# Two GroupNorm self-attention layers with residuals on four images

A Trainium2 kernel in raw Bass, and a series of changes to it. Each change is traced through the code, then its result is given.

The kernel runs two attention layers on four images of 256 tokens and 64 channels: a four-head layer with an output projection, then a single-head layer, each after a group normalisation and each with a residual. The host puts the channels on the partitions; every engine has one unrolled queue of small functions, and named semaphores are the only order between queues. Group statistics go through `spread` and a matmul (`hop`) into `hop_tile`, inside `bank_y`, and the vector and Pool queues turn them into a scale and a shift. Operands are split into a high and a low F32R part; scores, transposed scores and second-layer outputs rotate through four PSUM banks (`ring`), projections through two (`proj`), and `wait_bank` holds a matmul until the bank's last reader is done. Most constants are filled by Pool memsets that count up `const_ready`, and the sync queue stores `res` image by image.

## The inputs

The reference program's inputs, by name, type and shape:

~~~text
x: float32 [4, 16, 16, 64]
L0_conv_gn_scale: float32 [64]
L0_conv_gn_bias: float32 [64]
L0_conv_w_qkv: float32 [64, 192]
L0_conv_w_out: float32 [64, 64]
L0_conv_b_out: float32 [64]
L1_conv_gamma: float32 [64]
L1_conv_beta: float32 [64]
L1_conv_Wq: float32 [64, 64]
L1_conv_bq: float32 [64]
L1_conv_Wk: float32 [64, 64]
L1_conv_bk: float32 [64]
L1_conv_Wv: float32 [64, 64]
L1_conv_bv: float32 [64]
L1_conv_Wp: float32 [64, 64]
L1_conv_bp: float32 [64]
~~~

## The kernel

This version passes the check below.

~~~python
from contextlib import ExitStack
import numpy as np
import concourse.bass as bass
from concourse import mybir
F32 = mybir.dt.float32
F32R = mybir.dt.float32r
ALU = mybir.AluOpType
ACT = mybir.ActivationFunctionType
AX_X = mybir.AxisListType.X
B, N, C = 4, 256, 64
HALF = 128
HEADS = 4
HD = C // HEADS
PAIRS = HEADS // 2
GROUPS = 8
SCALE = float(C) ** -0.5
EPS0, EPS1 = 1e-5, 1e-3
HW = 32
RING = 4
PROJ = 2
LO1_POOL = 3
_cols = {}
_width = [0]
def _place(*names_and_widths):
    for name, width in names_and_widths:
        _cols[name] = (_width[0], _width[0] + width)
        _width[0] += width
    return _width[0]
BN = 6
MEMBERS = C // GROUPS
HOPW = MEMBERS * BN
END_A = _place(("group", 128), ("vec", 16), ("member", HOPW))
END_B = _place(("qkv0", 3 * C), ("ksub", 128))
WIDTH = _place(("qk1", 2 * C), ("eye2", C), ("v1t", 2 * C), ("p1", C), ("bp", C), ("out0", C))
V_SCALE0, V_BIAS0, V_SCALE1, V_BIAS1, V_BQ, V_BK, V_BV, V_QMASK = range(8)
def _tiles(text):
    return tuple((name, *map(int, numbers)) for name, *numbers in (word.split(".") for word in text.split()))
RING_TILES = _tiles("""
    S.0.0 S.0.1 S.0.2 S.0.3 T.0.0 T.0.1 T.0.2 T.0.3 S.1.0 S.1.1 S.1.2 T.1.0 T.1.1 S.1.3
    T.1.2 S.2.0 T.1.3 S.2.1 S.2.2 T.2.0 S.2.3 T.2.1 T.2.2 S.3.0 T.2.3 S.3.1 S.3.2 T.3.0 T.3.1 S.3.3
    T.3.2 T.3.3 S1.0 S1.1 T1.0 T1.1 S1.2 PV1.0 PV1.1 T1.2 S1.3.0 S1.3.1 PV1.2 T1.3.0 T1.3.1 PV1.3.0
    PV1.3.1""")
PROJ_TILES = _tiles("""
    K.0 Q.0 WV K.1 Q.1 V.0 Q.2 K.2 V.1 Q.3 K.3 V.2 V.3 Q1.0 K1.0 Q1.1 K1.1 VN.0 VN.1 Q1.2 K1.2 VN.2
    Q1.3 K1.3 VN.3""")
def tokens(dram):
    return dram.rearrange("b h w c -> b (h w) c").rearrange("b (p t) c -> p b (t c)", t=2)
def build(nc, x, params, out):
    with ExitStack() as ctx:
        def sb(name, shape, dt=F32):
            return ctx.enter_context(nc.sbuf_tensor(name, shape, dt))
        def sem(name):
            return ctx.enter_context(nc.semaphore(name))
        par = sb("par", [128, WIDTH])
        def P(name):
            a, z = _cols[name]
            return par[:, a:z]
        def V(i, rows=C):
            a = _cols["vec"][0] + i
            return par[0:rows, a:a + 1]
        def wide0(i):
            return P("qkv0")[:, i * C:(i + 1) * C].rearrange("p (m h d) -> p m h d", m=PAIRS, h=2).unsqueeze(3).broadcast_to(
                [128, PAIRS, 2, 4, HD])
        def wide1():
            return P("qk1").rearrange("p (i c) -> p i c", i=2).unsqueeze(2).broadcast_to([128, 2, 2, C])
        xin = sb("xin", [C, B, N])
        wqk_h, wqk_l = (sb(n, [128, 2, PAIRS, 2, 4, HD], F32R) for n in ("wqk_h", "wqk_l"))
        wv0_h, wv0_l = sb("wv0_h", [128, C], F32R), sb("wv0_l", [128, C], F32R)
        w1_h, w1_l = sb("w1_h", [128, 2, 2, C], F32R), sb("w1_l", [128, 2, 2, C], F32R)
        wvn_h = sb("wvn_h", [128, 3, C], F32R)
        wvp_l = sb("wvp_l", [128, C], F32R)
        ident = sb("ident", [128, 128], F32R)
        ksub = sb("ksub", [128, 128], F32R)
        row = sb("row", [C, C])
        row_s = sb("row_s", [C, C], F32R)
        share = sb("share", [C, 128])
        share_r = sb("share_r", [C, 128], F32R)
        idle = sb("idle", [128, 128], mybir.dt.bfloat16)
        eye = sb("eye", [128, 128])
        warm = sb("warm", [128, 1])
        half = sb("half", [C, B])
        bn = sb("bn", [C, 2, B, 6])
        mv = sb("mv", [C, 2, B, 2])
        spread = sb("spread", [128, 2, B, MEMBERS, BN])
        nmean = sb("nmean", [C, 2, B])
        rstd = sb("rstd", [C, 2, B])
        sc = sb("sc", [C, 2, B])
        tb = sb("tb", [C, 2, B])
        xn0 = sb("xn0", [C, B, N])
        xs0 = sb("xs0", [128, B, N], F32R)
        qs = sb("qs", [128, B, PAIRS, N], F32R)
        ks = sb("ks", [128, B, PAIRS, N], F32R)
        v0 = sb("v0", [128, B, 2, HEADS, HW])
        nmax = sb("nmax", [128, B, HEADS, 2], F32R)
        pt = sb("pt", [128, B, HEADS, 2, N])
        ot = sb("ot", [128, B, N])
        rden = sb("rden", [128, B, 8])
        rn = sb("rn", [128, B, 8, 32])
        rt = sb("rt", [128, B, N])
        xn1 = sb("xn1", [C, B, N])
        xs1 = sb("xs1", [128, B, N], F32R)
        qs1 = sb("qs1", [128, B, N], F32R)
        kh1, kl1 = sb("kh1", [128, B, N], F32R), sb("kl1", [128, B, N], F32R)
        vn = sb("vn", [128, B, 2, 2, C + 1])
        nmax1 = sb("nmax1", [128, B, 2], F32R)
        pt1 = sb("pt1", [128, B, 2, N])
        rden1 = sb("rden1", [128, B, 2])
        res = sb("res", [128, B, 2, C])
        ring = [ctx.enter_context(nc.psum_tensor(f"ring{i}", [128, 2, N], F32)) for i in range(RING)]
        proj = [ctx.enter_context(nc.psum_tensor(f"proj{i}", [128, 512], F32)) for i in range(PROJ)]
        bank_y = ctx.enter_context(nc.psum_tensor("bank_y", [128, 512], F32))
        bank_o = ctx.enter_context(nc.psum_tensor("bank_o", [128, 512], F32))
        HOP = N
        x_in = [sem(f"x_in{i}") for i in range(2)]
        a_in, b_in, c_in = sem("a_in"), sem("b_in"), sem("c_in")
        out_sent = sem("out_sent")
        const_ready = sem("const_ready")
        spread_zero = sem("spread_zero")
        idle_ready, eye_zero, eye_ready = sem("idle_ready"), sem("eye_zero"), sem("eye_ready")
        split_consts = sem("split_consts")
        w0_hi, wq_lo, wk_lo, wv_lo = sem("w0_hi"), sem("wq_lo"), sem("wk_lo"), sem("wv_lo")
        w1_hi, w1_lo = sem("w1_hi"), sem("w1_lo")
        wvp_made, wvp_hi, wvp_ready = sem("wvp_made"), sem("wvp_hi"), sem("wvp_ready")
        spread_ready, spread_hop, nmean_ready = sem("spread_ready"), sem("spread_hop"), sem("nmean_ready")
        var_ready, rstd_ready = sem("var_ready"), sem("rstd_ready")
        sc_ready, tb_ready = sem("sc_ready"), sem("tb_ready")
        xn_ready, xhi_ready = sem("xn_ready"), sem("xhi_ready")
        xs_ready0, xs_ready = sem("xs_ready0"), sem("xs_ready")
        q_made, k_made, k_less, v_made = sem("q_made"), sem("k_made"), sem("k_less"), sem("v_made")
        q_hi, k_hi = sem("q_hi"), sem("k_hi")
        q_ready, k_ready, v_ready = sem("q_ready"), sem("k_ready"), sem("v_ready")
        s_made, s_max = sem("s_made"), sem("s_max")
        t_made, exp_done = sem("t_made"), sem("exp_done")
        pv_made, y_made = sem("pv_made"), sem("y_made")
        ot_ready, rden_ready, rn_ready, rt_ready = sem("ot_ready"), sem("rden_ready"), sem("rn_ready"), sem("rt_ready")
        xn1_ready, xhi1_ready, xs1_ready = sem("xn1_ready"), sem("xhi1_ready"), sem("xs1_ready")
        xs1_early = sem("xs1_early")
        q1_made, k1_made, vn_made = sem("q1_made"), sem("k1_made"), sem("vn_made")
        q1_hi, k1_hi, vn_ready = sem("q1_hi"), sem("k1_hi"), sem("vn_ready")
        q1_ready, k1_ready = sem("q1_ready"), sem("k1_ready")
        s1_made, s1_max = sem("s1_made"), sem("s1_max")
        t1_made, exp1_done, pv1_made = sem("t1_made"), sem("exp1_done"), sem("pv1_made")
        res_ready = sem("res_ready")
        dve_step = sem("dve_step")
        read_by = {"S": s_max, "T": exp_done, "S1": s1_max, "T1": exp1_done,
                   "WV": wvp_ready, "Q": q_ready, "K": k_ready, "V": v_ready, "Q1": q1_ready,
                   "K1": k1_ready, "VN": vn_ready, "PV1": res_ready}
        def bank(*tile):
            if tile in RING_TILES:
                return ring[RING_TILES.index(tile) % RING]
            return proj[PROJ_TILES.index(tile) % PROJ]
        def wait_bank(pe, tiles, *tile):
            before = tiles.index(tile) - (RING if tiles is RING_TILES else PROJ)
            if before >= 0:
                name, image, part = (*tiles[before], 0, 0)[:3]
                pe.wait_ge(read_by[name], (HEADS * image if name in ("S", "T") else image) + part + 1)
        def nth(b, half=0):
            return b + half + 1
        def token_tiles(t):
            return slice(t * HALF, (t + 1) * HALF)
        def o1_tile(b, *half):
            tiles = 2 - len(half)
            return bank("PV1", b, *half)[:, 0, 0:tiles * (C + 1)].rearrange("p (t c) -> p t c", t=tiles)
        CHAINS = [(0, 0, 1), (0, 1, B)] + [(1, b, b + 1) for b in range(B)]
        CHAINS0 = len(CHAINS) - B
        def chain_of(layer, b):
            return next(i for i, (l, a, z) in enumerate(CHAINS) if l == layer and a <= b < z)
        def hop_tile(i):
            _, a, z = CHAINS[i]
            return bank_y[:, HOP:HOP + (z - a) * HOPW].rearrange("p (b m s) -> p b m s", b=z - a, m=MEMBERS)
        block = ctx.enter_context(nc.Block())
        @block.sync
        def _(sp):
            sp.dma_start(xin[:, 0:1, :], x[:, 0:1, :]).then_inc(x_in[0], 16)
            sp.dma_start(xin[:, 1:B, :], x[:, 1:B, :]).then_inc(x_in[1], 16)
            sp.dma_start(par[:, END_B:WIDTH], params[:, END_B:WIDTH]).then_inc(c_in, 16)
            for b in range(B):
                sp.wait_ge(res_ready, nth(b, int(b == B - 1)))
                sp.dma_start(tokens(out)[:, b, :], res[:, b, :, :].rearrange("p t c -> p (t c)")).then_inc(out_sent, 16)
            sp.wait_ge(out_sent, 16 * B)
        @block.gpsimd
        def _(pool):
            nc.gpsimd.memset(idle[:], 1.0).then_inc(idle_ready, 1)
            nc.gpsimd.memset(spread[:], 0.0).then_inc(spread_zero, 1)
            pool.wait_ge(spread_zero, 1)
            for layer, eps in enumerate((EPS0, EPS1)):
                ins = nc.gpsimd.memset(spread[:, layer, :, :, 2::3], eps * N / 2)
            ins.then_inc(const_ready, 1)
            nc.gpsimd.memset(eye[:], 0.0).then_inc(eye_zero, 1)
            pool.wait_ge(eye_zero, 1)
            nc.gpsimd.affine_select(out=eye[:, :], in_=eye[:, :], compare_op=ALU.not_equal, fill=1.0, base=0,
                                    pattern=[[-1, 128]], channel_multiplier=1).then_inc(eye_ready, 1)
            nc.gpsimd.memset(half[:], -0.5).then_inc(const_ready, 1)
            nc.gpsimd.memset(share[:], 1 / 32).then_inc(const_ready, 1)
            nc.gpsimd.memset(v0[:], 1.0).then_inc(const_ready, 1)
            nc.gpsimd.memset(rn[:, :, :, HD:HD + 1], 1.0).then_inc(const_ready, 1)
            nc.gpsimd.memset(rn[:, :, :, HD + 1:32], 0.0).then_inc(const_ready, 1)
            nc.gpsimd.memset(vn[:], 1.0).then_inc(const_ready, 1)
            def inverse_std(i):
                layer, a, z = CHAINS[i]
                pool.wait_ge(const_ready, 2)
                pool.wait_ge(var_ready, i + 1)
                nc.gpsimd.tensor_tensor(rstd[:, layer, a:z], mv[:, layer, a:z, 1], half[:, a:z],
                                        ALU.pow).then_inc(rstd_ready, 1)
            def x_lo(b):
                pool.wait_ge(xhi_ready, b + 1)
                nc.gpsimd.tensor_tensor(xs0[C:128, b, :], xn0[:, b, :], xs0[0:C, b, :].bitcast(F32),
                                        ALU.subtract).then_inc(xs_ready, 1)
            def x_lo1(b):
                pool.wait_ge(xhi1_ready, b + 1)
                nc.gpsimd.tensor_tensor(xs1[C:128, b, :], xn1[:, b, :], xs1[0:C, b, :].bitcast(F32),
                                        ALU.subtract).then_inc(xs1_early, 1)
            def weights_q_lo():
                pool.wait_ge(w0_hi, 2)
                nc.gpsimd.tensor_tensor(wqk_l[:, 0], wide0(0), wqk_h[:, 0].bitcast(F32), ALU.subtract).then_inc(wq_lo, 1)
            def weights1_lo():
                pool.wait_ge(w1_hi, 1)
                nc.gpsimd.tensor_tensor(w1_l[:], wide1(), w1_h[:].bitcast(F32), ALU.subtract).then_inc(w1_lo, 1)
            inverse_std(0)
            pool.wait_ge(rstd_ready, 1)
            weights_q_lo()
            pool.wait_ge(wq_lo, 1)
            inverse_std(1)
            pool.wait_ge(rstd_ready, 2)
            x_lo(1)
            pool.wait_ge(xs_ready, 1)
            x_lo(2)
            pool.wait_ge(xs_ready, 2)
            x_lo(3)
            pool.wait_ge(xs_ready, 3)
            weights1_lo()
            pool.wait_ge(w1_lo, 1)
            inverse_std(2)
            pool.wait_ge(rstd_ready, 3)
            x_lo1(0)
            pool.wait_ge(xs1_early, 1)
            inverse_std(3)
            pool.wait_ge(rstd_ready, 4)
            x_lo1(1)
            pool.wait_ge(xs1_early, 2)
            inverse_std(4)
            pool.wait_ge(rstd_ready, 5)
            x_lo1(2)
            pool.wait_ge(xs1_early, 3)
            inverse_std(5)
        @block.scalar
        def _(act):
            act.dma_start(par[:, 0:END_A], params[:, 0:END_A]).then_inc(a_in, 16)
            act.dma_start(par[:, END_A:END_B], params[:, END_A:END_B]).then_inc(b_in, 16)
            act.wait_ge(idle_ready, 1)
            nc.scalar.activation(warm[:], idle[:, 0:1], ACT.Exp)
            def weights0_hi():
                act.wait_ge(b_in, 16)
                nc.scalar.copy(wqk_h[:, 1], wide0(1)).then_inc(w0_hi, 1)
                nc.scalar.copy(wqk_h[:, 0], wide0(0)).then_inc(w0_hi, 1)
                nc.scalar.copy(wv0_h[:], P("qkv0")[:, 2 * C:3 * C]).then_inc(w0_hi, 1)
            def constants():
                act.wait_ge(eye_ready, 1)
                act.wait_ge(b_in, 16)
                nc.scalar.copy(ident[:], eye[:]).then_inc(split_consts, 1)
                nc.scalar.copy(ksub[:], P("ksub")).then_inc(split_consts, 1)
                act.wait_ge(const_ready, 3)
                nc.scalar.copy(share_r[:], share[:]).then_inc(split_consts, 1)
            def weights1_hi():
                act.wait_ge(c_in, 16)
                nc.scalar.copy(w1_h[:], wide1()).then_inc(w1_hi, 1)
                nc.scalar.copy(wvn_h[:, 1:3, :], P("eye2").unsqueeze(1).broadcast_to([128, 2, C])).then_inc(w1_hi, 1)
            def weights_vp_hi():
                act.wait_ge(wvp_made, 1)
                nc.scalar.copy(wvn_h[:, 0, :], bank("WV")[:, 0:C]).then_inc(wvp_hi, 1)
            def x_norm_hi():
                act.wait_ge(x_in[0], 16)
                act.wait_ge(sc_ready, 1)
                act.wait_ge(tb_ready, 1)
                nc.scalar.activation(xs0[0:C, 0, :], xin[:, 0, :], ACT.Identity,
                                     bias=tb[:, 0, 0:1], scale=sc[:, 0, 0:1]).then_inc(xhi_ready, 1)
            def x_norm(b):
                act.wait_ge(x_in[1], 16)
                act.wait_ge(sc_ready, chain_of(0, b) + 1)
                act.wait_ge(tb_ready, chain_of(0, b) + 1)
                nc.scalar.activation(xn0[:, b, :], xin[:, b, :], ACT.Identity,
                                     bias=tb[:, 0, b:b + 1], scale=sc[:, 0, b:b + 1]).then_inc(xn_ready, 1)
            def x_hi(b):
                act.wait_ge(xn_ready, b + 1)
                nc.scalar.copy(xs0[0:C, b, :], xn0[:, b, :]).then_inc(xhi_ready, 1)
            def q_hi_part(b):
                act.wait_ge(q_made, b + 1)
                nc.scalar.copy(qs[:, b, :, :], bank("Q", b)[:, :].rearrange("p (m n) -> p m n", m=PAIRS)).then_inc(q_hi, 1)
            def k_hi_part(b):
                act.wait_ge(k_made, b + 1)
                nc.scalar.copy(ks[:, b, :, :], bank("K", b)[:, :].rearrange("p (m n) -> p m n", m=PAIRS)).then_inc(k_hi, 1)
            def k_all(b):
                act.wait_ge(k_less, b + 1)
                nc.scalar.copy(ks[:, b, :, :], bank("K", b)[:, :].rearrange("p (m n) -> p m n", m=PAIRS)).then_inc(k_ready, 1)
            def v_copy(b):
                act.wait_ge(const_ready, 4)
                act.wait_ge(v_made, b + 1)
                nc.scalar.copy(v0[:, b, :, :, 0:HD],
                               bank("V", b)[:, 0:2 * C].rearrange("p (t h d) -> p t h d", t=2, h=HEADS)).then_inc(v_ready, 1)
            def exp(b, h):
                act.wait_ge(t_made, HEADS * b + h + 1)
                nc.scalar.activation(pt[:, b, h, :, :], bank("T", b, h)[:, :, :], ACT.Exp,
                                     scale=SCALE).then_inc(exp_done, 1)
            def x_norm1(b):
                act.wait_ge(sc_ready, chain_of(1, b) + 1)
                act.wait_ge(tb_ready, chain_of(1, b) + 1)
                nc.scalar.activation(xn1[:, b, :], bank_y[0:C, 0:N], ACT.Identity,
                                     bias=tb[:, 1, b:b + 1], scale=sc[:, 1, b:b + 1]).then_inc(xn1_ready, 1)
            def x_hi1(b):
                act.wait_ge(xn1_ready, b + 1)
                nc.scalar.copy(xs1[0:C, b, :], xn1[:, b, :]).then_inc(xhi1_ready, 1)
            def q_hi1_part(b):
                act.wait_ge(q1_made, b + 1)
                nc.scalar.activation(qs1[0:C, b, :], bank("Q1", b)[0:C, 0:N], ACT.Identity, bias=V(V_BQ)).then_inc(q1_hi, 1)
            def k_hi1_part(b):
                act.wait_ge(k1_made, b + 1)
                nc.scalar.activation(kh1[:, b, :], bank("K1", b)[:, 0:N], ACT.Identity, bias=V(V_BK, 128)).then_inc(k1_hi, 1)
            def vn_copy(b):
                act.wait_ge(vn_made, b + 1)
                act.wait_ge(const_ready, 7)
                nc.scalar.copy(vn[:, b, :, :, 0:C],
                               bank("VN", b)[:, 0:N].rearrange("p (t g c) -> p t g c", t=2, g=2)).then_inc(vn_ready, 1)
            def exp1(b, *half):
                act.wait_ge(t1_made, nth(b, *half))
                if half:
                    nc.scalar.activation(pt1[:, b, :, token_tiles(half[0])], bank("T1", b, *half)[:, 0, :].rearrange("p (t n) -> p t n", t=2),
                                         ACT.Exp, scale=SCALE).then_inc(exp1_done, 1)
                else:
                    nc.scalar.activation(pt1[:, b, :, :], bank("T1", b)[:, :, :], ACT.Exp, scale=SCALE).then_inc(exp1_done, 1)
            weights0_hi(); x_norm_hi(); constants(); k_hi_part(0); q_hi_part(0); k_all(0); weights1_hi(); x_norm(1)
            x_hi(1); weights_vp_hi(); exp(0, 0); x_norm(2); x_hi(2); k_hi_part(1); exp(0, 1); x_norm(3)
            q_hi_part(1); k_all(1); exp(0, 2); v_copy(0); exp(0, 3); q_hi_part(2); k_hi_part(2)
            x_hi(3); k_all(2); exp(1, 0); exp(1, 1); exp(1, 2); exp(1, 3); v_copy(1); q_hi_part(3); exp(2, 0)
            k_hi_part(3); x_norm1(0); k_all(3); exp(2, 1); exp(2, 2); x_hi1(0); exp(2, 3); v_copy(2)
            v_copy(3); exp(3, 0); x_norm1(1); q_hi1_part(0); x_hi1(1); k_hi1_part(0); exp(3, 1); exp(3, 2)
            exp(3, 3); q_hi1_part(1); k_hi1_part(1); x_norm1(2); vn_copy(0); x_hi1(2); vn_copy(1)
            k_hi1_part(2); q_hi1_part(2); exp1(0); exp1(1); x_norm1(3); x_hi1(3); vn_copy(2); q_hi1_part(3)
            k_hi1_part(3); exp1(2); vn_copy(3); exp1(3, 0); exp1(3, 1)
        @block.vector
        def _(dve):
            steps = [0]
            def then(ins):
                ins.then_inc(dve_step, 1)
                steps[0] += 1
                dve.wait_ge(dve_step, steps[0])
            def dve_then(ins):
                ins.then_inc(dve_step, 1)
                steps[0] += 1
            def dve_wait():
                dve.wait_ge(dve_step, steps[0])
            def group_spread(i):
                layer, a, z = CHAINS[i]
                for b in range(a, z):
                    ins = nc.vector.bn_stats(bn[:, layer, b, :], xin[:, b, :] if layer == 0 else bank_y[0:C, 0:N])
                then(ins)
                dve.wait_ge(const_ready, 1)
                nc.vector.tensor_tensor(spread[0:C, layer, a:z], P("member")[0:C, :].rearrange("p (m s) -> p m s", m=MEMBERS).unsqueeze(1).broadcast_to(
                                        [C, z - a, MEMBERS, BN]),
                                        bn[:, layer, a:z, :].unsqueeze(2).broadcast_to([C, z - a, MEMBERS, BN]),
                                        ALU.mult).then_inc(spread_ready, 1)
            def stats(i):
                dve.wait_ge(x_in[i], 16)
                group_spread(i)
            def stats1(b):
                dve.wait_ge(y_made, b + 1)
                group_spread(chain_of(1, b))
            def group_var(i):
                layer, a, z = CHAINS[i]
                dve.wait_ge(spread_hop, i + 1)
                for b in range(a, z):
                    ins = nc.vector.bn_aggr(mv[:, layer, b, :], hop_tile(i)[0:C, b - a].rearrange("p m s -> p (m s)"))
                ins.then_inc(var_ready, 1)
                dve.wait_ge(var_ready, i + 1)
                nc.vector.tensor_scalar(nmean[:, layer, a:z], mv[:, layer, a:z, 0], V((V_SCALE0, V_SCALE1)[layer]), -1.0,
                                        ALU.mult, ALU.mult).then_inc(nmean_ready, 1)
            def scale_shift(i):
                layer, a, z = CHAINS[i]
                s = (slice(None), layer, slice(a, z))
                shift = V((V_BIAS0, V_BIAS1)[layer])
                dve.wait_ge(rstd_ready, i + 1)
                dve.wait_ge(nmean_ready, i + 1)
                if z - a > 1:
                    dve_then(nc.vector.tensor_tensor(tb[s], nmean[s], rstd[s], ALU.mult))
                nc.vector.tensor_scalar(sc[s], rstd[s], V((V_SCALE0, V_SCALE1)[layer]), None, ALU.mult).then_inc(sc_ready, 1)
                if z - a > 1:
                    dve_wait()
                    nc.vector.tensor_scalar(tb[s], tb[s], shift, None, ALU.add).then_inc(tb_ready, 1)
                else:
                    nc.vector.scalar_tensor_tensor(tb[s], nmean[s], rstd[s], shift, ALU.mult, ALU.add).then_inc(tb_ready, 1)
            def x_norm(b):
                dve.wait_ge(tb_ready, 1)
                nc.vector.tensor_scalar(xn0[:, 0, :], xin[:, 0, :], sc[:, 0, 0:1], tb[:, 0, 0:1],
                                        ALU.mult, ALU.add).then_inc(xn_ready, 1)
            def x_lo(b):
                dve.wait_ge(xn_ready, 1)
                dve.wait_ge(xhi_ready, 1)
                nc.vector.tensor_tensor(xs0[C:128, 0, :], xn0[:, 0, :], xs0[0:C, 0, :].bitcast(F32),
                                        ALU.subtract).then_inc(xs_ready0, 1)
            def weights0_lo():
                dve.wait_ge(w0_hi, 1)
                nc.vector.tensor_tensor(wqk_l[:, 1], wide0(1), wqk_h[:, 1].bitcast(F32), ALU.subtract).then_inc(wk_lo, 1)
            def weights_v_lo():
                dve.wait_ge(w0_hi, 3)
                nc.vector.tensor_tensor(wv0_l[:], P("qkv0")[:, 2 * C:3 * C], wv0_h[:].bitcast(F32), ALU.subtract).then_inc(wv_lo, 1)
            def weights_vp_lo():
                dve.wait_ge(wvp_hi, 1)
                nc.vector.tensor_tensor(wvp_l[:], bank("WV")[:, 0:C], wvn_h[:, 0, :].bitcast(F32), ALU.subtract)
                then(nc.vector.tensor_tensor(row[:], bank("WV")[0:C, 128:128 + C], P("bp")[0:C, :], ALU.add))
                then(nc.vector.tensor_copy(row_s[:], row[:]))
                nc.vector.scalar_tensor_tensor(row_s[:], row_s[:].bitcast(F32), V(V_QMASK), row[:],
                                               ALU.mult, ALU.add).then_inc(wvp_ready, 1)
            def q_lo(b):
                dve.wait_ge(q_hi, b + 1)
                nc.vector.scalar_tensor_tensor(qs[:, b, :, :], qs[:, b, :, :].bitcast(F32), V(V_QMASK, 128),
                                               bank("Q", b)[:, :].rearrange("p (m n) -> p m n", m=PAIRS),
                                               ALU.mult, ALU.add).then_inc(q_ready, 1)
            def smax(b, h):
                dve.wait_ge(s_made, HEADS * b + h + 1)
                nc.vector.tensor_reduce(nmax[:, b, h, :], bank("S", b, h)[:, :, :], AX_X, ALU.max,
                                        negate=True).then_inc(s_max, 1)
            def out_turned(b):
                dve.wait_ge(pv_made, b + 1)
                nc.vector.transpose(ot[:, b, :], bank_o[:, 0:N]).then_inc(ot_ready, 1)
            def out_denominator(b):
                dve.wait_ge(ot_ready, b + 1)
                nc.vector.reciprocal(rden[:, b, :], blocks(b)[:, :, HD]).then_inc(rden_ready, 1)
            def out_divided(b):
                dve.wait_ge(rden_ready, b + 1)
                dve.wait_ge(const_ready, 6)
                nc.vector.tensor_tensor(rn[:, b, :, 0:HD], blocks(b)[:, :, 0:HD],
                                        rden[:, b, :].unsqueeze(2).broadcast_to([128, 8, HD]), ALU.mult).then_inc(rn_ready, 1)
            def out_turned_back(b):
                dve.wait_ge(rn_ready, b + 1)
                nc.vector.transpose(rt[:, b, :], rn[:, b, :, :].rearrange("p k r -> p (k r)")).then_inc(rt_ready, 1)
            def blocks(b):
                return ot[:, b, :].rearrange("p (k r) -> p k r", r=32)
            def x_lo1(b):
                dve.wait_ge(xhi1_ready, b + 1)
                nc.vector.tensor_tensor(xs1[C:128, b, :], xn1[:, b, :], xs1[0:C, b, :].bitcast(F32),
                                        ALU.subtract).then_inc(xs1_ready, 1)
            def q_lo1(b):
                dve.wait_ge(q1_hi, b + 1)
                nc.vector.scalar_tensor_tensor(qs1[C:128, b, :], bank("Q1", b)[0:C, 0:N], V(V_BQ),
                                               qs1[0:C, b, :].bitcast(F32), ALU.add, ALU.subtract).then_inc(q1_ready, 1)
            def k_lo1(b):
                dve.wait_ge(k1_hi, b + 1)
                nc.vector.scalar_tensor_tensor(kl1[:, b, :], bank("K1", b)[:, 0:N], V(V_BK, 128), kh1[:, b, :].bitcast(F32),
                                               ALU.add, ALU.subtract).then_inc(k1_ready, 1)
            def smax1(b, *half):
                dve.wait_ge(s1_made, nth(b, *half))
                if half:
                    nc.vector.tensor_reduce(nmax1[:, b, half[0]:half[0] + 1], bank("S1", b, *half)[:, 0, :], AX_X, ALU.max,
                                            negate=True).then_inc(s1_max, 1)
                else:
                    nc.vector.tensor_reduce(nmax1[:, b, :], bank("S1", b)[:, :, :], AX_X, ALU.max,
                                            negate=True).then_inc(s1_max, 1)
            def final(b, *half):
                dve.wait_ge(pv1_made, nth(b, *half))
                o1 = o1_tile(b, *half)
                tiles = half or (0, 1)
                then(nc.vector.reciprocal(rden1[:, b, tiles[0]:tiles[-1] + 1], o1[:, :, C]))
                for i, t in enumerate(tiles):
                    ins = nc.vector.scalar_tensor_tensor(res[:, b, t, :], o1[:, i, 0:C], rden1[:, b, t:t + 1],
                                                         vn[:, b, t, 1, 0:C], ALU.mult, ALU.add)
                ins.then_inc(res_ready, 1)
            dve.wait_ge(a_in, 16)
            stats(0); group_var(0); weights0_lo(); scale_shift(0); x_norm(0); x_lo(0); stats(1); q_lo(0)
            group_var(1); scale_shift(1); smax(0, 0); weights_vp_lo(); smax(0, 1); smax(0, 2); smax(0, 3); q_lo(1); weights_v_lo(); smax(1, 0)
            smax(1, 1); smax(1, 2); q_lo(2); out_turned(0); out_denominator(0); out_divided(0)
            out_turned_back(0); smax(1, 3); smax(2, 0); stats1(0); smax(2, 1); smax(2, 2)
            group_var(2); q_lo(3); scale_shift(2); smax(2, 3); out_turned(1); out_denominator(1)
            out_divided(1); out_turned_back(1); smax(3, 0); stats1(1); smax(3, 1); smax(3, 2)
            group_var(3); out_turned(2); out_denominator(2); scale_shift(3); out_divided(2)
            out_turned_back(2); smax(3, 3); q_lo1(0); stats1(2); k_lo1(0); group_var(4)
            q_lo1(1); k_lo1(1); scale_shift(4); out_turned(3); out_denominator(3); out_divided(3)
            out_turned_back(3); smax1(0); stats1(3); smax1(1); q_lo1(2); group_var(5)
            k_lo1(2); scale_shift(5); smax1(2); x_lo1(3); final(0); final(1); q_lo1(3); k_lo1(3); smax1(3, 0)
            smax1(3, 1); final(2); final(3, 0); final(3, 1)
        @block.tensor
        def _(pe):
            def hop(i):
                layer, a, z = CHAINS[i]
                pe.wait_ge(a_in, 16)
                if i >= 1:
                    pe.wait_ge(var_ready, i)
                pe.wait_ge(spread_ready, i + 1)
                pe.wait_ge(const_ready, 1)
                pe.matmul(hop_tile(i), P("group"), spread[:, layer, a:z], start=True, stop=True).then_inc(spread_hop, 1)
            def weights_vp():
                pe.wait_ge(c_in, 16)
                wait_bank(pe, PROJ_TILES, "WV")
                pe.matmul(bank("WV")[:, 0:C], P("v1t")[0:C, :], P("p1")[0:C, :], start=True, stop=True)
                pe.matmul(bank("WV")[0:C, 128:128 + C], V(V_BV).broadcast_to([C, C]), P("p1")[0:C, :], start=True, stop=True).then_inc(wvp_made, 1)
            def x_split(b):
                if b == 0:
                    pe.wait_ge(xs_ready0, 1)
                else:
                    pe.wait_ge(xs_ready, b)
            def x_split1(b):
                if b < LO1_POOL:
                    pe.wait_ge(xs1_early, b + 1)
                else:
                    pe.wait_ge(xs1_ready, b - LO1_POOL + 1)
            def q_or_k(kind, b, i, low, made):
                pe.wait_ge(low, 1)
                x_split(b)
                wait_bank(pe, PROJ_TILES, kind, b)
                for p in range(PAIRS):
                    o = bank(kind, b)[:, p * N:(p + 1) * N]
                    pe.matmul(o, wqk_h[:, i, p].rearrange("p h r d -> p (h r d)"), xs0[:, b, :], start=(p == 0), stop=False, skip_group_check=True)
                    mm = pe.matmul(o, wqk_l[:, i, p].rearrange("p h r d -> p (h r d)"), xs0[:, b, :], start=False, stop=True, skip_group_check=True)
                mm.then_inc(made, 1)
            def q(b):
                q_or_k("Q", b, 0, wq_lo, q_made)
            def k(b):
                q_or_k("K", b, 1, wk_lo, k_made)
            def k_minus_hi(b):
                pe.wait_ge(k_hi, b + 1)
                pe.wait_ge(split_consts, 2)
                pe.matmul(bank("K", b)[:, :], ksub[:, :], ks[:, b, :, :].rearrange("p m n -> p (m n)"),
                          start=False, stop=True, skip_group_check=True).then_inc(k_less, 1)
            def v(b):
                pe.wait_ge(wv_lo, 1)
                x_split(b)
                wait_bank(pe, PROJ_TILES, "V", b)
                for t in range(2):
                    o = bank("V", b)[:, t * C:(t + 1) * C]
                    x_t = xs0[:, b, t * HALF:(t + 1) * HALF]
                    pe.matmul(o, x_t, wv0_h[:, :], start=True, stop=False)
                    mm = pe.matmul(o, x_t, wv0_l[:, :], start=False, stop=True)
                mm.then_inc(v_made, 1)
            def rows(h):
                return slice(64 * (h % 2), 64 * (h % 2) + 64)
            def scores(b, h):
                pe.wait_ge(q_ready, b + 1)
                pe.wait_ge(k_ready, b + 1)
                wait_bank(pe, RING_TILES, "S", b, h)
                for t in range(2):
                    mm = pe.matmul(bank("S", b, h)[:, t, :], qs[rows(h), b, h // 2, t * HALF:(t + 1) * HALF],
                                   ks[rows(h), b, h // 2, :], start=True, stop=True)
                mm.then_inc(s_made, 1)
            def minus_max(o, nm):
                for t in range(2):
                    pe.matmul(o[:, :, t * HALF:(t + 1) * HALF], nm[:, t:t + 1].broadcast_to([128, 128]),
                              ident[:, :].unsqueeze(1).broadcast_to([128, 2, 128]),
                              start=(t == 0), stop=False, skip_group_check=True)
            def scores_t(b, h):
                pe.wait_ge(s_max, HEADS * b + h + 1)
                wait_bank(pe, RING_TILES, "T", b, h)
                pe.wait_ge(split_consts, 1)
                o = bank("T", b, h)
                minus_max(o, nmax[:, b, h, :])
                for t in range(2):
                    mm = pe.matmul(o[:, t, :], ks[rows(h), b, h // 2, t * HALF:(t + 1) * HALF],
                                   qs[rows(h), b, h // 2, :], start=False, stop=(t == 1), skip_group_check=True)
                mm.then_inc(t_made, 1)
            def pv(b):
                pe.wait_ge(v_ready, b + 1)
                pe.wait_ge(exp_done, HEADS * (b + 1))
                if b >= 1:
                    pe.wait_ge(ot_ready, b)
                for t in range(2):
                    for h in range(HEADS):
                        mm = pe.matmul(bank_o[HW * h:HW * (h + 1), 0:N], v0[:, b, t, h, :], pt[:, b, h, t, :],
                                       start=(t == 0), stop=(t == 1))
                mm.then_inc(pv_made, 1)
            def y_input(b):
                x_split(b)
                pe.wait_ge(w1_hi, 2)
                if b >= 1:
                    pe.wait_ge(xn1_ready, b)
                else:
                    pe.wait_ge(var_ready, CHAINS0)
                pe.matmul(bank_y[:, 0:N], wvn_h[:, 1:3, :].rearrange("p g c -> p (g c)"), xs0[:, b, :],
                          start=True, stop=False, skip_group_check=True)
            def y(b):
                pe.wait_ge(rt_ready, b + 1)
                pe.matmul(bank_y[0:C, 0:N], P("out0"), rt[:, b, :], start=False, stop=True,
                          skip_group_check=True).then_inc(y_made, 1)
            def q_or_k1(kind, b, i, made):
                pe.wait_ge(w1_lo, 1)
                x_split1(b)
                wait_bank(pe, PROJ_TILES, kind, b)
                o = bank(kind, b)[:, 0:N]
                pe.matmul(o, w1_h[:, i].rearrange("p r c -> p (r c)"), xs1[:, b, :], start=True, stop=False)
                pe.matmul(o, w1_l[:, i].rearrange("p r c -> p (r c)"), xs1[:, b, :], start=False, stop=True).then_inc(made, 1)
            def q1(b):
                q_or_k1("Q1", b, 0, q1_made)
            def k1(b):
                q_or_k1("K1", b, 1, k1_made)
            def vn1(b):
                pe.wait_ge(split_consts, 3)
                pe.wait_ge(wvp_ready, 1)
                x_split1(b)
                wait_bank(pe, PROJ_TILES, "VN", b)
                for t in range(2):
                    x_t = xs1[:, b, t * HALF:(t + 1) * HALF]
                    o = bank("VN", b)[:, t * 2 * C:(t + 1) * 2 * C]
                    pe.matmul(o, x_t, wvn_h[:, 0:2, :].rearrange("p g c -> p (g c)"), start=(t == 0), stop=False,
                              skip_group_check=True)
                    pe.matmul(o[:, 0:C], x_t, wvp_l[:, :], start=False, stop=False, skip_group_check=True)
                mm = pe.matmul(bank("VN", b)[:, 0:N].rearrange("p (t g c) -> p t g c", t=2, g=2)[:, :, 1, :], share_r[:, :],
                               row_s[:, :].unsqueeze(1).broadcast_to([C, 2, C]), start=False, stop=True,
                               skip_group_check=True)
                mm.then_inc(vn_made, 1)
            def scores1(b, *half):
                pe.wait_ge(q1_ready, b + 1)
                pe.wait_ge(k1_ready, b + 1)
                wait_bank(pe, RING_TILES, "S1", b, *half)
                for i, t in enumerate(half or (0, 1)):
                    o, q_t = bank("S1", b, *half)[:, i, :], qs1[:, b, t * HALF:(t + 1) * HALF]
                    pe.matmul(o, q_t, kh1[:, b, :], start=True, stop=False)
                    mm = pe.matmul(o, q_t, kl1[:, b, :], start=False, stop=True)
                mm.then_inc(s1_made, 1)
            def scores1_t(b, *half):
                pe.wait_ge(s1_max, nth(b, *half))
                wait_bank(pe, RING_TILES, "T1", b, *half)
                o = bank("T1", b, *half)
                if half:
                    t = half[0]
                    o, queries = o[:, 0, :].rearrange("p (t n) -> p t n", t=2), token_tiles(t)
                    pe.matmul(o, nmax1[:, b, t:t + 1].broadcast_to([128, 128]),
                              ident[:, :].unsqueeze(1).broadcast_to([128, 2, 128]),
                              start=True, stop=False, skip_group_check=True)
                else:
                    minus_max(o, nmax1[:, b, :])
                    queries = slice(0, N)
                for j in range(2):
                    for part in (kh1, kl1):
                        mm = pe.matmul(o[:, j, :], part[:, b, token_tiles(j)], qs1[:, b, queries],
                                       start=False, stop=(j == 1 and part is kl1), skip_group_check=True)
                mm.then_inc(t1_made, 1)
            def pv1(b, *half):
                pe.wait_ge(vn_ready, b + 1)
                pe.wait_ge(exp1_done, nth(b, *half))
                wait_bank(pe, RING_TILES, "PV1", b, *half)
                o1 = o1_tile(b, *half)
                for i, t in enumerate(half or (0, 1)):
                    for j in range(2):
                        mm = pe.matmul(o1[:, i, :], pt1[:, b, j, token_tiles(t)], vn[:, b, j, 0, :],
                                       start=(j == 0), stop=(j == 1))
                mm.then_inc(pv1_made, 1)
            def keep_warm(times):
                for _ in range(times):
                    pe.matmul(bank_o[:, 0:128], idle[:, :], idle[:, :], start=True, stop=True)
            pe.wait_ge(idle_ready, 1)
            keep_warm(26); hop(0); keep_warm(38); k(0); q(0); k_minus_hi(0); keep_warm(4); hop(1); keep_warm(6)
            scores(0, 0); scores(0, 1); scores(0, 2); scores(0, 3); scores_t(0, 0); weights_vp(); k(1); scores_t(0, 1)
            q(1); y_input(0); k_minus_hi(1); scores_t(0, 2); scores_t(0, 3); scores(1, 0); v(0); scores(1, 1); q(2)
            scores(1, 2); k(2); pv(0); k_minus_hi(2); scores_t(1, 0); scores_t(1, 1); scores(1, 3)
            scores_t(1, 2); scores(2, 0); y(0); scores_t(1, 3); scores(2, 1); scores(2, 2); v(1)
            q(3); scores_t(2, 0); hop(2); scores(2, 3); k(3); pv(1); k_minus_hi(3); scores_t(2, 1)
            scores_t(2, 2); y_input(1); scores(3, 0); scores_t(2, 3); y(1); v(2); scores(3, 1); scores(3, 2)
            pv(2); hop(3); v(3); scores_t(3, 0); scores_t(3, 1); scores(3, 3); q1(0)
            k1(0); y_input(2); y(2); scores_t(3, 2); scores_t(3, 3); q1(1); k1(1)
            hop(4); pv(3); vn1(0); scores1(0); vn1(1); y_input(3); y(3); scores1(1); q1(2); k1(2)
            scores1_t(0); hop(5); scores1_t(1); vn1(2); scores1(2); pv1(0); pv1(1)
            q1(3); k1(3); scores1_t(2); vn1(3); scores1(3, 0); scores1(3, 1); pv1(2); scores1_t(3, 0)
            scores1_t(3, 1); pv1(3, 0); pv1(3, 1)
def kernel(x, L0_conv_gn_scale, L0_conv_gn_bias, L0_conv_w_qkv, L0_conv_w_out, L0_conv_b_out,
           L1_conv_gamma, L1_conv_beta, L1_conv_Wq, L1_conv_bq, L1_conv_Wk, L1_conv_bk,
           L1_conv_Wv, L1_conv_bv, L1_conv_Wp, L1_conv_bp):
    import concourse.bacc as bacc
    from concourse.bass_utils import run_bass_kernel_spmd
    params = np.zeros((128, WIDTH), np.float32)
    def put(name, value, rows=slice(0, 128)):
        a, z = _cols[name]
        params[rows, a:z] = value
    def twice(w):
        return np.concatenate([w, w], axis=0)
    size = C // GROUPS
    put("group", np.tile(np.kron(np.eye(GROUPS), np.ones((size, size))), (1, 2)), slice(0, C))
    put("group", 1.0 / C, slice(C, 128))
    own = np.arange(C) % size
    member = np.eye(size)[own]
    put("member", np.repeat(member, BN, axis=1), slice(0, C))
    for i, vec in ((V_SCALE0, L0_conv_gn_scale), (V_BIAS0, L0_conv_gn_bias),
                   (V_SCALE1, L1_conv_gamma), (V_BIAS1, L1_conv_beta), (V_BQ, L1_conv_bq),
                   (V_BK, L1_conv_bk), (V_BV, L1_conv_bv)):
        params[:, _cols["vec"][0] + i] = twice(np.asarray(vec))
    part = np.arange(128) % 64 // HD
    params[:, _cols["vec"][0] + V_QMASK] = np.where(part >= 2, -1.0, 0.0)
    put("ksub", np.diag(np.where(part % 2 == 1, -1.0, 0.0)))
    qkv = np.asarray(L0_conv_w_qkv).reshape(C, HEADS, 3, HD)
    put("qkv0", twice(qkv.transpose(0, 2, 1, 3).reshape(C, 3 * C)))
    w_out = np.zeros((HEADS, 32, C), np.float32)
    w_out[:, 0:HD, :] = np.asarray(L0_conv_w_out).reshape(HEADS, HD, C)
    w_out[0, HD, :] = np.asarray(L0_conv_b_out)
    put("out0", w_out.reshape(128, C))
    put("qk1", twice(np.concatenate([np.asarray(L1_conv_Wq), np.asarray(L1_conv_Wk)], axis=1)))
    put("eye2", twice(np.eye(C)))
    put("v1t", np.tile(np.asarray(L1_conv_Wv).T, (2, 2)))
    put("p1", twice(np.asarray(L1_conv_Wp)))
    put("bp", np.asarray(L1_conv_bp)[None, :])
    channels_first = np.ascontiguousarray(np.asarray(x).reshape(B, HALF, 2, C).transpose(3, 0, 2, 1).reshape(C, B, N))
    arrays = {"x_dram": channels_first, "params_dram": params}
    nc = bacc.Bacc("TRN2", target_bir_lowering=False, num_devices=1)
    ins = [nc.dram_tensor(n, a.shape, mybir.dt.from_np(a.dtype), kind="ExternalInput").ap() for n, a in arrays.items()]
    out = nc.dram_tensor("out_0_dram", (B, 16, 16, C), F32, kind="ExternalOutput").ap()
    build(nc, ins[0], ins[1], out)
    return run_bass_kernel_spmd(nc, [arrays], core_ids=[0]).results[0]["out_0_dram"]
~~~

## The check

Each version is built for the chip and then run in the instruction-level simulator with its race detector on. The run must end, and the outputs must be finite and agree with the reference within bounds. A version can fail by a data race (a PSUM bank conflict among them), a semaphore race, a deadlock, NaN or inf, wrong values, a read of memory that it has not written, or a refusal by the build. The simulator fills memory that was never written with NaN and refuses most reads of bytes that still belong to an earlier tile.

## Change 1, to the kernel above

~~~diff
--- before.py
+++ after.py
@@ -327,9 +327,9 @@
                                          ACT.Exp, scale=SCALE).then_inc(exp1_done, 1)
                 else:
                     nc.scalar.activation(pt1[:, b, :, :], bank("T1", b)[:, :, :], ACT.Exp, scale=SCALE).then_inc(exp1_done, 1)
-            weights0_hi(); x_norm_hi(); constants(); k_hi_part(0); q_hi_part(0); k_all(0); weights1_hi(); x_norm(1)
-            x_hi(1); weights_vp_hi(); exp(0, 0); x_norm(2); x_hi(2); k_hi_part(1); exp(0, 1); x_norm(3)
-            q_hi_part(1); k_all(1); exp(0, 2); v_copy(0); exp(0, 3); q_hi_part(2); k_hi_part(2)
+            weights0_hi(); constants(); x_norm_hi(); weights1_hi(); k_hi_part(0); x_norm(1)
+            q_hi_part(0); x_hi(1); k_all(0); weights_vp_hi(); x_norm(2); x_norm(3); k_hi_part(1); x_hi(2); q_hi_part(1)
+            exp(0, 0); k_all(1); exp(0, 1); exp(0, 2); v_copy(0); exp(0, 3); q_hi_part(2); k_hi_part(2)
             x_hi(3); k_all(2); exp(1, 0); exp(1, 1); exp(1, 2); exp(1, 3); v_copy(1); q_hi_part(3); exp(2, 0)
             k_hi_part(3); x_norm1(0); k_all(3); exp(2, 1); exp(2, 2); x_hi1(0); exp(2, 3); v_copy(2)
             v_copy(3); exp(3, 0); x_norm1(1); q_hi1_part(0); x_hi1(1); k_hi1_part(0); exp(3, 1); exp(3, 2)
@@ -464,8 +464,9 @@
                                                          vn[:, b, t, 1, 0:C], ALU.mult, ALU.add)
                 ins.then_inc(res_ready, 1)
             dve.wait_ge(a_in, 16)
-            stats(0); group_var(0); weights0_lo(); scale_shift(0); x_norm(0); x_lo(0); stats(1); q_lo(0)
-            group_var(1); scale_shift(1); smax(0, 0); weights_vp_lo(); smax(0, 1); smax(0, 2); smax(0, 3); q_lo(1); weights_v_lo(); smax(1, 0)
+            stats(0); group_var(0); weights0_lo(); scale_shift(0); x_norm(0); stats(1); x_lo(0); group_var(1)
+            scale_shift(1)
+            q_lo(0); smax(0, 0); weights_vp_lo(); smax(0, 1); smax(0, 2); smax(0, 3); q_lo(1); weights_v_lo(); smax(1, 0)
             smax(1, 1); smax(1, 2); q_lo(2); out_turned(0); out_denominator(0); out_divided(0)
             out_turned_back(0); smax(1, 3); smax(2, 0); stats1(0); smax(2, 1); smax(2, 2)
             group_var(2); q_lo(3); scale_shift(2); smax(2, 3); out_turned(1); out_denominator(1)
@@ -644,11 +645,12 @@
                 for _ in range(times):
                     pe.matmul(bank_o[:, 0:128], idle[:, :], idle[:, :], start=True, stop=True)
             pe.wait_ge(idle_ready, 1)
-            keep_warm(26); hop(0); keep_warm(38); k(0); q(0); k_minus_hi(0); keep_warm(4); hop(1); keep_warm(6)
-            scores(0, 0); scores(0, 1); scores(0, 2); scores(0, 3); scores_t(0, 0); weights_vp(); k(1); scores_t(0, 1)
-            q(1); y_input(0); k_minus_hi(1); scores_t(0, 2); scores_t(0, 3); scores(1, 0); v(0); scores(1, 1); q(2)
+            keep_warm(20); hop(0); keep_warm(16); hop(1); k(0); keep_warm(4); q(0); k_minus_hi(0); y_input(0)
+            keep_warm(14)
+            scores(0, 0); scores(0, 1); weights_vp(); k(1); scores(0, 2); scores(0, 3); q(1); scores_t(0, 0); k_minus_hi(1)
+            scores_t(0, 1); scores_t(0, 2); scores_t(0, 3); scores(1, 0); v(0); scores(1, 1); q(2)
             scores(1, 2); k(2); pv(0); k_minus_hi(2); scores_t(1, 0); scores_t(1, 1); scores(1, 3)
-            scores_t(1, 2); scores(2, 0); y(0); scores_t(1, 3); scores(2, 1); scores(2, 2); v(1)
+            scores_t(1, 2); scores(2, 0); y(0); scores_t(1, 3); scores(2, 1); scores(2, 2); v(1);
             q(3); scores_t(2, 0); hop(2); scores(2, 3); k(3); pv(1); k_minus_hi(3); scores_t(2, 1)
             scores_t(2, 2); y_input(1); scores(3, 0); scores_t(2, 3); y(1); v(2); scores(3, 1); scores(3, 2)
             pv(2); hop(3); v(3); scores_t(3, 0); scores_t(3, 1); scores(3, 3); q1(0)
@@ -692,7 +694,7 @@
     put("v1t", np.tile(np.asarray(L1_conv_Wv).T, (2, 2)))
     put("p1", twice(np.asarray(L1_conv_Wp)))
     put("bp", np.asarray(L1_conv_bp)[None, :])
-    channels_first = np.ascontiguousarray(np.asarray(x).reshape(B, HALF, 2, C).transpose(3, 0, 2, 1).reshape(C, B, N))
+    channels_first = np.ascontiguousarray(np.asarray(x).reshape(B, N, C).transpose(2, 0, 1))
     arrays = {"x_dram": channels_first, "params_dram": params}
     nc = bacc.Bacc("TRN2", target_bir_lowering=False, num_devices=1)
     ins = [nc.dram_tensor(n, a.shape, mybir.dt.from_np(a.dtype), kind="ExternalInput").ap() for n, a in arrays.items()]
~~~

The change reorders early calls on the scalar, vector and tensor queues, trims `keep_warm`, and lays `channels_first` out in plain token order on the host. Two things are to be checked: whether `y_input(0)` opens its group in `bank_y` only after `group_var(1)` has read `hop_tile(1)`, and whether the column order of `channels_first` agrees with the token order in which `tokens(out)` stores `res`.

`CHAINS` gives image 0 to chain 0 and images 1 to 3 to chain 1, so `CHAINS0` is 2. `hop_tile(1)` covers columns 256 to 399 of `bank_y`, and `y_input(0)` opens columns 0 to 255 of that bank. It stands behind `pe.wait_ge(var_ready, CHAINS0)`; the second increment of `var_ready` sits on the last `bn_aggr` of `group_var(1)`, and the vector queue is strict FIFO. The tile has been read before the group opens.

`tokens(out)` groups tokens as `"b (p t) c -> p b (t c)", t=2`, so row p, tile t of `res` is stored as token 2p + t. `vn1` and `scores1` take tile t from column `t * HALF` on, so that row comes from column 128t + p. The host now writes `reshape(B, N, C).transpose(2, 0, 1)`, which puts token n in column n; the row carries token 128t + p.

128t + p equals 2p + t only for tokens 0 and 255. The two vector transposes cancel, so 254 of 256 tokens per image are stored in another token's place: wrong values.

Verdict: it gives wrong values.

Result: the version gave wrong values.

~~~text
output 0 (4, 16, 16, 64): relative error 1.376e+00 (under 2e-2 is asked for); farthest at (1, 11, 13, 26): -4.268797874450684 for 3.872323989868164
~~~

## Change 2, to the kernel above

~~~diff
--- before.py
+++ after.py
@@ -259,7 +259,7 @@
                 act.wait_ge(b_in, 16)
                 nc.scalar.copy(ident[:], eye[:]).then_inc(split_consts, 1)
                 nc.scalar.copy(ksub[:], P("ksub")).then_inc(split_consts, 1)
-                act.wait_ge(const_ready, 3)
+                act.wait_ge(const_ready, 2)
                 nc.scalar.copy(share_r[:], share[:]).then_inc(split_consts, 1)
             def weights1_hi():
                 act.wait_ge(c_in, 16)
@@ -293,7 +293,7 @@
                 act.wait_ge(k_less, b + 1)
                 nc.scalar.copy(ks[:, b, :, :], bank("K", b)[:, :].rearrange("p (m n) -> p m n", m=PAIRS)).then_inc(k_ready, 1)
             def v_copy(b):
-                act.wait_ge(const_ready, 4)
+                act.wait_ge(const_ready, 3)
                 act.wait_ge(v_made, b + 1)
                 nc.scalar.copy(v0[:, b, :, :, 0:HD],
                                bank("V", b)[:, 0:2 * C].rearrange("p (t h d) -> p t h d", t=2, h=HEADS)).then_inc(v_ready, 1)
~~~

The change lowers two scalar-queue thresholds on `const_ready`, from 3 to 2 before the copy into `share_r` and from 4 to 3 in `v_copy`. Two things are to be checked: whether the memset of `share` is ordered before the copy in `constants()`, and whether the memset of `v0` is ordered before `v_copy(0)` writes its part of that buffer.

`const_ready` counts Pool memsets in order: the last `spread` fill makes 1, `half` 2, `share` 3, `v0` 4. A threshold of 2 therefore reaches only as far as `half`. On the scalar queue, however, `x_norm_hi()` precedes `constants()` and holds at `act.wait_ge(sc_ready, 1)`. That increment comes from `scale_shift(0)`, behind `dve.wait_ge(rstd_ready, 1)`, and `inverse_std(0)`, which raises `rstd_ready`, follows every memset on the Pool queue. By the Trainium skill (GPSIMD Engine Reference), an instruction completes only when all eight cores are done, and a core starts the next one after its share of the last. `share` is filled before the copy.

`v_copy(0)` now waits for 3, while `v0` makes 4. It also waits for `v_made` at 1. `v(0)` waits for `wv_lo`, raised by `weights_v_lo()`, which the vector queue runs after `scale_shift(0)` and so after `rstd_ready` reached 1. Each core did its share of the `v0` memset before it turned to `inverse_std(0)`, whose completion counts cores 4 to 7 too although it covers 64 partitions, so the 1.0 fill is complete before `v_copy(0)` writes columns `0:HD`.

Verdict: it passes the check.

Result: the version passed the check.

## Change 3, to the kernel above

~~~diff
--- before.py
+++ after.py
@@ -190,6 +190,11 @@
             pool.wait_ge(eye_zero, 1)
             nc.gpsimd.affine_select(out=eye[:, :], in_=eye[:, :], compare_op=ALU.not_equal, fill=1.0, base=0,
                                     pattern=[[-1, 128]], channel_multiplier=1).then_inc(eye_ready, 1)
+            nc.gpsimd.memset(spread[C:128], 0.0).then_inc(spread_zero, 1)
+            pool.wait_ge(spread_zero, 1)
+            for layer, eps in enumerate((EPS0, EPS1)):
+                ins = nc.gpsimd.memset(spread[C:128, layer, :, :, 2::3], eps * N / 2)
+            ins.then_inc(const_ready, 1)
             nc.gpsimd.memset(half[:], -0.5).then_inc(const_ready, 1)
             nc.gpsimd.memset(share[:], 1 / 32).then_inc(const_ready, 1)
             nc.gpsimd.memset(v0[:], 1.0).then_inc(const_ready, 1)
@@ -327,9 +332,9 @@
                                          ACT.Exp, scale=SCALE).then_inc(exp1_done, 1)
                 else:
                     nc.scalar.activation(pt1[:, b, :, :], bank("T1", b)[:, :, :], ACT.Exp, scale=SCALE).then_inc(exp1_done, 1)
-            weights0_hi(); x_norm_hi(); constants(); k_hi_part(0); q_hi_part(0); k_all(0); weights1_hi(); x_norm(1)
-            x_hi(1); weights_vp_hi(); exp(0, 0); x_norm(2); x_hi(2); k_hi_part(1); exp(0, 1); x_norm(3)
-            q_hi_part(1); k_all(1); exp(0, 2); v_copy(0); exp(0, 3); q_hi_part(2); k_hi_part(2)
+            weights0_hi(); constants(); x_norm_hi(); weights1_hi(); k_hi_part(0); x_norm(1)
+            q_hi_part(0); x_hi(1); k_all(0); weights_vp_hi(); x_norm(2); x_norm(3); k_hi_part(1); x_hi(2); q_hi_part(1)
+            exp(0, 0); k_all(1); exp(0, 1); exp(0, 2); v_copy(0); exp(0, 3); q_hi_part(2); k_hi_part(2)
             x_hi(3); k_all(2); exp(1, 0); exp(1, 1); exp(1, 2); exp(1, 3); v_copy(1); q_hi_part(3); exp(2, 0)
             k_hi_part(3); x_norm1(0); k_all(3); exp(2, 1); exp(2, 2); x_hi1(0); exp(2, 3); v_copy(2)
             v_copy(3); exp(3, 0); x_norm1(1); q_hi1_part(0); x_hi1(1); k_hi1_part(0); exp(3, 1); exp(3, 2)
@@ -353,7 +358,6 @@
                 for b in range(a, z):
                     ins = nc.vector.bn_stats(bn[:, layer, b, :], xin[:, b, :] if layer == 0 else bank_y[0:C, 0:N])
                 then(ins)
-                dve.wait_ge(const_ready, 1)
                 nc.vector.tensor_tensor(spread[0:C, layer, a:z], P("member")[0:C, :].rearrange("p (m s) -> p m s", m=MEMBERS).unsqueeze(1).broadcast_to(
                                         [C, z - a, MEMBERS, BN]),
                                         bn[:, layer, a:z, :].unsqueeze(2).broadcast_to([C, z - a, MEMBERS, BN]),
@@ -464,8 +468,9 @@
                                                          vn[:, b, t, 1, 0:C], ALU.mult, ALU.add)
                 ins.then_inc(res_ready, 1)
             dve.wait_ge(a_in, 16)
-            stats(0); group_var(0); weights0_lo(); scale_shift(0); x_norm(0); x_lo(0); stats(1); q_lo(0)
-            group_var(1); scale_shift(1); smax(0, 0); weights_vp_lo(); smax(0, 1); smax(0, 2); smax(0, 3); q_lo(1); weights_v_lo(); smax(1, 0)
+            stats(0); group_var(0); weights0_lo(); scale_shift(0); x_norm(0); stats(1); x_lo(0); group_var(1)
+            scale_shift(1)
+            q_lo(0); smax(0, 0); weights_vp_lo(); smax(0, 1); smax(0, 2); smax(0, 3); q_lo(1); weights_v_lo(); smax(1, 0)
             smax(1, 1); smax(1, 2); q_lo(2); out_turned(0); out_denominator(0); out_divided(0)
             out_turned_back(0); smax(1, 3); smax(2, 0); stats1(0); smax(2, 1); smax(2, 2)
             group_var(2); q_lo(3); scale_shift(2); smax(2, 3); out_turned(1); out_denominator(1)
@@ -644,11 +649,12 @@
                 for _ in range(times):
                     pe.matmul(bank_o[:, 0:128], idle[:, :], idle[:, :], start=True, stop=True)
             pe.wait_ge(idle_ready, 1)
-            keep_warm(26); hop(0); keep_warm(38); k(0); q(0); k_minus_hi(0); keep_warm(4); hop(1); keep_warm(6)
-            scores(0, 0); scores(0, 1); scores(0, 2); scores(0, 3); scores_t(0, 0); weights_vp(); k(1); scores_t(0, 1)
-            q(1); y_input(0); k_minus_hi(1); scores_t(0, 2); scores_t(0, 3); scores(1, 0); v(0); scores(1, 1); q(2)
+            keep_warm(20); hop(0); keep_warm(16); hop(1); k(0); keep_warm(4); q(0); k_minus_hi(0); y_input(0)
+            keep_warm(14)
+            scores(0, 0); scores(0, 1); weights_vp(); k(1); scores(0, 2); scores(0, 3); q(1); scores_t(0, 0); k_minus_hi(1)
+            scores_t(0, 1); scores_t(0, 2); scores_t(0, 3); scores(1, 0); v(0); scores(1, 1); q(2)
             scores(1, 2); k(2); pv(0); k_minus_hi(2); scores_t(1, 0); scores_t(1, 1); scores(1, 3)
-            scores_t(1, 2); scores(2, 0); y(0); scores_t(1, 3); scores(2, 1); scores(2, 2); v(1)
+            scores_t(1, 2); scores(2, 0); y(0); scores_t(1, 3); scores(2, 1); scores(2, 2); v(1);
             q(3); scores_t(2, 0); hop(2); scores(2, 3); k(3); pv(1); k_minus_hi(3); scores_t(2, 1)
             scores_t(2, 2); y_input(1); scores(3, 0); scores_t(2, 3); y(1); v(2); scores(3, 1); scores(3, 2)
             pv(2); hop(3); v(3); scores_t(3, 0); scores_t(3, 1); scores(3, 3); q1(0)
@@ -692,7 +698,7 @@
     put("v1t", np.tile(np.asarray(L1_conv_Wv).T, (2, 2)))
     put("p1", twice(np.asarray(L1_conv_Wp)))
     put("bp", np.asarray(L1_conv_bp)[None, :])
-    channels_first = np.ascontiguousarray(np.asarray(x).reshape(B, HALF, 2, C).transpose(3, 0, 2, 1).reshape(C, B, N))
+    channels_first = np.ascontiguousarray(np.asarray(x).reshape(B, N, C).transpose(2, 0, 1))
     arrays = {"x_dram": channels_first, "params_dram": params}
     nc = bacc.Bacc("TRN2", target_bir_lowering=False, num_devices=1)
     ins = [nc.dram_tensor(n, a.shape, mybir.dt.from_np(a.dtype), kind="ExternalInput").ap() for n, a in arrays.items()]
~~~

The change adds a second fill of `spread[C:128]` with its own `const_ready` increment, drops the vector queue's `const_ready` wait in `group_spread`, reorders three queues and alters the layout of `channels_first`. Two things are to be checked: whether every `const_ready` threshold still covers the memset its reader needs, and whether all accesses to `spread` by the pool, vector and tensor queues are ordered.

`const_ready` now rises at the first `spread` fill (1), the second (2), `half` (3), `share` (4) and `v0` (5). `constants()` still waits for 3 and now precedes `x_norm_hi()`, so the copy from `share` is unordered with its fill. That wait passes only after `half`, which Pool issues after the second `spread` fill.

In that second fill, `nc.gpsimd.memset(spread[C:128], 0.0)` follows `affine_select`, which writes `eye` on 128 partitions. The last Pool wait ahead of it is `pool.wait_ge(eye_zero, 1)`, which covers nothing after the `eye` memset. By the Trainium skill (GPSIMD Engine Reference), a Q7 core goes on once its own share is done. Shares count 16 rows from an operand's start: `x_lo` reads from partition 0 and writes from 64. Core 0 can write partitions 64 to 79 of `spread` while core 4 writes those of `eye`: two cores write the same partitions with no wait between, a race although the buffers differ.

The vector write of `spread[0:C]` has also lost its order against the first fill, but it stands behind `a_in` and `x_in[0]`; the Pool pair awaits no transfer.

Verdict: it fails with a data race.

Result: the version failed with a data race.

~~~text
RaceCondition: Serialization hazard (Pool instruction with Q7 core 4 writing SBUF partitions 64-79 then Pool instruction with Q7 core 0 writing SBUF partitions 64-79): the earlier instruction is Pool instruction #11 and engine Pool is only synchronized with Pool instructions through #9 when the current instruction issues; two Q7 cores both reading, or both writing, the same 16 SBUF partitions at the same time can corrupt data and hang the Pool engine (seen on trn2 hardware). Make the Pool engine wait for the earlier instruction's completion before it issues the current one.
Earlier instruction:
[cut]
~~~

## Change 4, to the kernel above

~~~diff
--- before.py
+++ after.py
@@ -353,7 +353,6 @@
                 for b in range(a, z):
                     ins = nc.vector.bn_stats(bn[:, layer, b, :], xin[:, b, :] if layer == 0 else bank_y[0:C, 0:N])
                 then(ins)
-                dve.wait_ge(const_ready, 1)
                 nc.vector.tensor_tensor(spread[0:C, layer, a:z], P("member")[0:C, :].rearrange("p (m s) -> p m s", m=MEMBERS).unsqueeze(1).broadcast_to(
                                         [C, z - a, MEMBERS, BN]),
                                         bn[:, layer, a:z, :].unsqueeze(2).broadcast_to([C, z - a, MEMBERS, BN]),
~~~

The change removes the vector queue's wait on `const_ready` before `group_spread` writes `spread[0:C]`. Two things are to be checked: whether the pool queue's memsets of `spread` are ordered before the `tensor_tensor` that writes `spread[0:C]`, and whether the waits left in `hop` cover both the pool-written and the vector-written rows that its matmul reads.

`nc.gpsimd.memset(spread[:], 0.0)` on Pool covers all 128 partitions and 384 columns, and two strided memsets follow before `const_ready` reaches 1. The vector `tensor_tensor` of `group_spread(0)` writes rows 0 to 63, columns 0 to 47 of the same buffer. The waits ahead of it are `a_in`, `x_in[0]` and `dve_step`: two count DMA completions and the third counts the queue's own `bn_stats`. None of them is raised by Pool, so the zero fill and the vector write of the same rows are unordered, and either can land last.

`hop(0)` waits for `spread_ready` at 1 and `const_ready` at 1, so its matmul follows both writers and covers both sets of rows. That orders the reader, not the writers against each other: it can read Pool's zeros where the products belong.

`group_spread(1)` comes after `group_var(0)`, which waits for `spread_hop` from `hop(0)`, so it is behind the memsets. The exposed write is the first one, and it is a data race with the zero fill.

Verdict: it fails with a data race.

Result: the version failed with a data race.

~~~text
RaceCondition: Single-core race (core 0)
WRITE(spread) without proper synchronization with prior op WRITE(spread) which is Pool instruction #6, but this WRITE is only synchronized with Pool instructions through #4.
Prior Instruction I-67 :  PL Memset out=[dt.float32@spread_set:[[384, 128], [1, 384]]] mode=Const constant=0  update:S[spread_zero]++1
Current Instruction I-304 : DVE TensorTensor wait:S[dve_step]>=1 out=[dt.float32@spread_set:[[384, 64], [1, 48]]] in=[dt.float32@par_set+144:[[1024, 64], [1, 48]], dt.float32@bn_set:[[48, 64], [6, 1], [0, 8], [1, 6]]] op=AluOpType.mult  update:S[spread_ready]++1
~~~

## Change 5, to the kernel above

~~~diff
--- before.py
+++ after.py
@@ -327,9 +327,9 @@
                                          ACT.Exp, scale=SCALE).then_inc(exp1_done, 1)
                 else:
                     nc.scalar.activation(pt1[:, b, :, :], bank("T1", b)[:, :, :], ACT.Exp, scale=SCALE).then_inc(exp1_done, 1)
-            weights0_hi(); x_norm_hi(); constants(); k_hi_part(0); q_hi_part(0); k_all(0); weights1_hi(); x_norm(1)
-            x_hi(1); weights_vp_hi(); exp(0, 0); x_norm(2); x_hi(2); k_hi_part(1); exp(0, 1); x_norm(3)
-            q_hi_part(1); k_all(1); exp(0, 2); v_copy(0); exp(0, 3); q_hi_part(2); k_hi_part(2)
+            weights0_hi(); constants(); x_norm_hi(); weights1_hi(); k_hi_part(0); x_norm(1)
+            q_hi_part(0); x_hi(1); k_all(0); weights_vp_hi(); x_norm(2); x_norm(3); k_hi_part(1); x_hi(2); q_hi_part(1)
+            exp(0, 0); k_all(1); exp(0, 1); exp(0, 2); v_copy(0); exp(0, 3); q_hi_part(2); k_hi_part(2)
             x_hi(3); k_all(2); exp(1, 0); exp(1, 1); exp(1, 2); exp(1, 3); v_copy(1); q_hi_part(3); exp(2, 0)
             k_hi_part(3); x_norm1(0); k_all(3); exp(2, 1); exp(2, 2); x_hi1(0); exp(2, 3); v_copy(2)
             v_copy(3); exp(3, 0); x_norm1(1); q_hi1_part(0); x_hi1(1); k_hi1_part(0); exp(3, 1); exp(3, 2)
@@ -644,11 +644,12 @@
                 for _ in range(times):
                     pe.matmul(bank_o[:, 0:128], idle[:, :], idle[:, :], start=True, stop=True)
             pe.wait_ge(idle_ready, 1)
-            keep_warm(26); hop(0); keep_warm(38); k(0); q(0); k_minus_hi(0); keep_warm(4); hop(1); keep_warm(6)
-            scores(0, 0); scores(0, 1); scores(0, 2); scores(0, 3); scores_t(0, 0); weights_vp(); k(1); scores_t(0, 1)
-            q(1); y_input(0); k_minus_hi(1); scores_t(0, 2); scores_t(0, 3); scores(1, 0); v(0); scores(1, 1); q(2)
+            keep_warm(20); hop(0); keep_warm(16); hop(1); k(0); keep_warm(4); q(0); k_minus_hi(0); y_input(0)
+            keep_warm(14)
+            scores(0, 0); scores(0, 1); weights_vp(); k(1); scores(0, 2); scores(0, 3); q(1); scores_t(0, 0); k_minus_hi(1)
+            scores_t(0, 1); scores_t(0, 2); scores_t(0, 3); scores(1, 0); v(0); scores(1, 1); q(2)
             scores(1, 2); k(2); pv(0); k_minus_hi(2); scores_t(1, 0); scores_t(1, 1); scores(1, 3)
-            scores_t(1, 2); scores(2, 0); y(0); scores_t(1, 3); scores(2, 1); scores(2, 2); v(1)
+            scores_t(1, 2); scores(2, 0); y(0); scores_t(1, 3); scores(2, 1); scores(2, 2); v(1);
             q(3); scores_t(2, 0); hop(2); scores(2, 3); k(3); pv(1); k_minus_hi(3); scores_t(2, 1)
             scores_t(2, 2); y_input(1); scores(3, 0); scores_t(2, 3); y(1); v(2); scores(3, 1); scores(3, 2)
             pv(2); hop(3); v(3); scores_t(3, 0); scores_t(3, 1); scores(3, 3); q1(0)
~~~

The change reorders early calls on the scalar and tensor queues and trims `keep_warm`, leaving the vector queue's order as it was. Two things are to be checked: whether the waits of `q_lo(0)`, `q_hi_part(0)`, `x_norm(1)` and `scale_shift(1)` can all be met in the printed queue orders, and whether `group_var(1)` has read `hop_tile(1)` before `y_input(0)` writes `bank_y`.

The scalar queue now runs `k_hi_part(0)`, `x_norm(1)`, then `q_hi_part(0)`. Image 1 lies in chain 1, so `x_norm(1)` waits for `sc_ready` at 2. The vector queue runs `stats(1); q_lo(0)`, then `group_var(1); scale_shift(1)`. `scale_shift(0)` brought `sc_ready` to 1; the second increment belongs to `scale_shift(1)`, behind `q_lo(0)`. `q_lo(0)` waits for `q_hi` at 1, whose first increment is `q_hi_part(0)`, behind `x_norm(1)`. Scalar waits for `scale_shift(1)`, vector waits for `q_hi_part(0)`, with `sc_ready` held at 1 and `q_hi` at 0. The circle is closed.

`y_input(0)` waits for `var_ready` at `CHAINS0`, which is 2, and the second increment sits on the last `bn_aggr` of `group_var(1)`. The read of `hop_tile(1)` would precede the write, but `group_var(1)` is behind `q_lo(0)`, so `var_ready` stays at 1.

The tensor queue finishes `q(0)` and `k_minus_hi(0)` and parks at `y_input(0)`; Pool parks in `inverse_std(1)` on the same count. No queue can release another: a deadlock.

Verdict: it deadlocks.

Result: the version deadlocked.

~~~text
DeadlockException: Deadlock detected!
simulate(): machine quiescent with 41 timeline(s) still parked — deadlock:
  core 0 I-156: parked on SemWait { wait: SyncWait { sync_type: semaphore, id: 126, ant_name: Some("sc_ready"), wait_mode: sem_ge_imm, wait_value: Some(2), wait_reg: None }, receive_overhead_ns: 4 }
  core 0 I-329: parked on SemWait { wait: SyncWait { sync_type: semaphore, id: 136, ant_name: Some("q_hi"), wait_mode: sem_ge_imm, wait_value: Some(1), wait_reg: None }, receive_overhead_ns: 7 }
  core 0 I-331: parked on DeviceAcquire { device: Engine { engine: DVE, component: WAIT_STAGE }, role: OTHER, parts: DeviceParts { mask: 65535, mode: 0 } }
  core 0 I-332: parked on DeviceAcquire { device: Engine { engine: DVE, component: WAIT_STAGE }, role: OTHER, parts: DeviceParts { mask: 65535, mode: 0 } }
[cut]
~~~
